# A change to a kernel

A Trainium2 kernel in Tile. Each change is traced through the code before it is run; then its result is given, and at the end why.

## The inputs

From the reference program:

~~~python
kernel_name = 'mk_conv_seq_d2_conv_nchw128_3aed2b'
~~~

The reference program's inputs, by name, type and shape:

~~~text
x: float32 [32, 128, 56, 56]
L0_conv_dw_kernel: float32 [128, 1, 7, 7]
L0_conv_dw_bias: float32 [128]
L0_conv_ln_gamma: float32 [128]
L0_conv_ln_beta: float32 [128]
L0_conv_Wg: float32 [128, 8]
L0_conv_bg: float32 [8]
L0_conv_W1: float32 [8, 128, 512]
L0_conv_b1: float32 [8, 512]
L0_conv_W2: float32 [8, 512, 128]
L0_conv_b2: float32 [8, 128]
L0_conv_layer_scale: float32 [128, 1, 1]
L1_conv_cv1_w: float32 [128, 128]
L1_conv_cv1_b: float32 [128]
L1_conv_dw_w: float32 [128, 1, 3, 3]
L1_conv_bn_g: float32 [128]
L1_conv_bn_b: float32 [128]
L1_conv_bn_m: float32 [128]
L1_conv_bn_v: float32 [128]
L1_conv_ln_g: float32 [128]
L1_conv_ln_b: float32 [128]
L1_conv_in_proj_w: float32 [512, 128]
L1_conv_conv1d_w: float32 [256, 1, 4]
L1_conv_conv1d_b: float32 [256]
L1_conv_x_proj_w: float32 [40, 256]
L1_conv_dt_proj_w: float32 [256, 8]
L1_conv_dt_proj_b: float32 [256]
L1_conv_A_log: float32 [256, 16]
L1_conv_D: float32 [256]
L1_conv_out_proj_w: float32 [128, 256]
L1_conv_cv2_w: float32 [128, 256]
L1_conv_cv2_b: float32 [128]
~~~

## The kernel

This version passes the check below. Parts that the changes do not touch are left out, as marked.

~~~python
import concourse.bass as bass
import concourse.tile as tile
from concourse import mybir
from concourse.masks import make_identity
F32 = mybir.dt.float32
I32 = mybir.dt.int32
AF = mybir.ActivationFunctionType
ALU = mybir.AluOpType
AX = mybir.AxisListType
PSUM = bass.MemoryType.PSUM
DRAM = bass.MemoryType.DRAM
C = 128
RW = C + 2
HW = 56
L = HW * HW
TT = 112
TPI = L // TT
E = 8
FF = 512
KF = FF // 128
GT = 4
DI = 256
DS = 16
DR = 8
DC = 4
XR = DR + 2 * DS
SB = 2
NQ1 = 7
ROWS1 = HW // NQ1
CH1 = L // NQ1
TPC1 = CH1 // TT
POOL_C = (0, 4, 6, 7, 12, 15)
HD = 64
NB0 = 4
TS = 62
TR = 10
def tile_kernel(tc: tile.TileContext, a: dict, out: bass.AP):
    nc = tc.nc
    N = a["x"].shape[0]
    T = N * L
    CAP = int(1.25 * T / E)
    ZR = E * CAP
    COLS = N * TPI
    QB = COLS // 128
    assert CAP % TT == 0
    x_d = a["x"].rearrange("n c h w -> n c (h w)")
    out_d = out.rearrange("n c h w -> n c (h w)")
    with (
        tc.tile_pool(name="dram", bufs=1, space=DRAM) as dram,
        tc.tile_pool(name="dram2", bufs=3, space=DRAM) as dram2,
        tc.tile_pool(name="const", bufs=1) as const,
    ):
        buf_d = dram.tile([E * CAP, RW], F32, name="buf_d")
        res_d = dram.tile([T, C], F32, name="res_d")
        zero = const.tile([TT, 1, RW], F32, name="zero")
        nc.gpsimd.memset(zero, 0.0)
        nc.gpsimd.memset(zero[:, :, C + 1].bitcast(I32), T)
        ident = const.tile([128, 128], F32, name="ident")
        make_identity(nc, ident)
        mean_w = const.tile([128, 128], F32, name="mean_w")
        nc.vector.memset(mean_w, 1.0 / C)
        perm = const.tile([TT, TT], F32, name="perm")
        nc.vector.memset(perm, 0.0)
        for k in (HW - 1, 3 * HW - 1):
            nc.gpsimd.affine_select(
                out=perm, in_=perm, compare_op=ALU.not_equal, fill=1.0, base=-k, pattern=[[1, TT]],
                channel_multiplier=1,
            )
        eps5 = const.tile([128, 1], F32, name="eps5")
        nc.vector.memset(eps5, 1e-5)
        eps6 = const.tile([128, 1], F32, name="eps6")
        nc.vector.memset(eps6, 1e-6)
        def column(v, name):
            t = const.tile([v.shape[0], 1], F32, name=name)
            nc.sync.dma_start(out=t, in_=v.unsqueeze(1))
            return t
        routed = tc.tile_pool(name="route", bufs=1)
        route = routed.__enter__()
        picks = [route.tile([TT, COLS], F32, name=f"pick{k}") for k in range(2)]
        less = route.tile([TT, COLS], F32, name="less")
        first = route.tile([TT, E], F32, name="first")
        for e in range(E):
            nc.vector.memset(first[:, e : e + 1], float(E - e))
        NP = HW // 2
        with (
            tc.tile_pool(name="w1", bufs=1) as wp,
            tc.tile_pool(name="c1", bufs=2) as cp,
            tc.tile_pool(name="pc1", bufs=3, space=PSUM) as pconv,
            tc.tile_pool(name="pi1", bufs=2, space=PSUM) as pin,
            tc.tile_pool(name="po1", bufs=2, space=PSUM) as pot,
            tc.tile_pool(name="pl1", bufs=1, space=PSUM) as plg,
        ):
            wg = wp.tile([C, E], F32, name="wg")
            nc.sync.dma_start(out=wg, in_=a["L0_conv_Wg"])
            def rows(v, n, name):
                t = wp.tile([TT, n], F32, name=name)
                nc.sync.dma_start(out=t, in_=v.partition_broadcast(TT))
                return t
            bg = rows(a["L0_conv_bg"], E, "bg")
            dwb = rows(a["L0_conv_dw_bias"], C, "dwb")
            lng = rows(a["L0_conv_ln_gamma"], C, "lng0")
            lnb = rows(a["L0_conv_ln_beta"], C, "lnb0")
            taps_d = dram.tile([C, TR * TS], F32, name="taps_d")
            toep_d = dram.tile([TT, C, 8, HW], F32, name="toep_d")
            slots2 = [wp.tile([TT, C, NB0 * (NP + 1)], F32, name=f"xc{i}") for i in range(2)]
            xt = wp.tile([C, (HW + 2) * HW], F32, name="xt")
            nc.gpsimd.memset(xt, 0.0)
            taps = xt[:, : TR * TS].rearrange("c (y x) -> c y x", x=TS)
            dwk = a["L0_conv_dw_kernel"].rearrange("c o h w -> (c o) h w")
            for y in range(7):
                nc.sync.dma_start(out=taps[:, 7 - y, 52:59], in_=dwk[:, y, :])
            nc.sync.dma_start(out=taps_d, in_=xt[:, : TR * TS])
            nc.gpsimd.memset(xt[:, :HW], 0.0)
            def fill(b, i):
                n = b * NB0 + i
                nc.sync.dma_start(out=xt[:, HW : HW + L], in_=x_d[n])
                for j0 in range(0, NP + 1, 4):
                    w = min(4, NP + 1 - j0)
                    p = pin.tile([TT, 4, C], F32, name="p_in")
                    for j in range(w):
                        nc.tensor.transpose(p[:, j, :], xt[:, (j0 + j) * TT : (j0 + j + 1) * TT], ident)
                    o = i * (NP + 1) + j0
                    nc.scalar.copy(slots2[b % 2][:, :, o : o + w], p[:, :w, :].rearrange("p j c -> p c j"))
            def conv(b, c0):
                tp = []
                for c in range(c0, c0 + 4, 2):
                    t = cp.tile([TT, 2, 8, HW], F32, name="toep", bufs=5)
                    if b == 0:
                        raw = cp.tile([TT, 2, 8, TS], F32, name="raw", tag="xa", bufs=3)
                        for r in range(2):
                            nc.sync.dma_start(
                                out=raw[r * HW : (r + 1) * HW].rearrange("k c y x -> k c (y x)"),
                                in_=bass.AP(
                                    tensor=taps_d.tensor, offset=c * TR * TS + (1 - r) * TS,
                                    ap=[[1, HW], [TR * TS, 2], [1, 8 * TS]],
                                ),
                            )
                        nc.scalar.copy(t, raw[:, :, :, :HW])
                        nc.gpsimd.dma_start(out=toep_d[:, c : c + 2], in_=t)
                    else:
                        nc.sync.dma_start(out=t, in_=toep_d[:, c : c + 2])
                    tp.append(t)
                s4 = slots2[b % 2][:, c0 : c0 + 4, :].rearrange("p c (i j) -> p c i j", i=NB0)
                pc = pconv.tile([TT, 4, NB0, NP], F32, name="pc")
                for c in range(4):
                    for k, o in enumerate((1, 2, 0, 3)):
                        lo, hi = max(0, 1 - o), min(NP, NP + 2 - o)
                        nc.tensor.matmul(
                            pc[:, c, :, lo:hi], lhsT=tp[c // 2][:, c % 2, 6 - 2 * o : 8 - 2 * o, :],
                            rhs=s4[:, c, :, lo + o - 1 : hi + o - 1], start=k == 0, stop=k == 3,
                        )
                nc.vector.tensor_tensor(
                    s4[:, :, :, :NP].rearrange("p c i j -> p c i j"), pc,
                    dwb[:, c0 : c0 + 4].unsqueeze(2).unsqueeze(3).to_broadcast([TT, 4, NB0, NP]), ALU.add,
                )
            def norm(b, i, q):
# ... lines 157 to 159 left out
                st = cp.tile([TT, w, 6], F32, name="st")
                mv = cp.tile([TT, w, 2], F32, name="mv")
# ... lines 162 to 165 left out
                rs = cp.tile([TT, w], F32, name="rs")
                nc.scalar.activation(rs, mv[:, :, 1], AF.Sqrt, bias=eps6[:TT])
                nc.vector.reciprocal(rs, rs)
                nm = cp.tile([TT, w], F32, name="nm")
                nc.vector.scalar_tensor_tensor(nm, mv[:, :, 0], -1.0, rs, ALU.mult, ALU.mult)
                xa = cp.tile([TT, 2 * 8 * TS], F32, name="xa", bufs=3)[:, : w * C].rearrange("p (j c) -> p j c", c=C)
                for j in range(w):
                    nc.scalar.activation(
                        xa[:, j, :], xv[:, :, j], AF.Identity, bias=nm[:, j : j + 1], scale=rs[:, j : j + 1]
                    )
                nc.gpsimd.tensor_tensor(xa, xa, lng.unsqueeze(1).to_broadcast([TT, w, C]), ALU.mult)
                nc.gpsimd.tensor_tensor(xa, xa, lnb.unsqueeze(1).to_broadcast([TT, w, C]), ALU.add)
                col = (b * NB0 + i) * TPI + q * w
                nc.sync.dma_start(
                    out=res_d[col * TT : (col + w) * TT, :].rearrange("(k p) c -> p k c", p=TT), in_=xa
                )
                pl = plg.tile([TT, w, E], F32, name="p_lg")
                for j0 in range(0, w, 4):
                    g = min(4, w - j0)
                    p = pot.tile([C, 4, TT], F32, name="p_xa")
                    for j in range(g):
                        nc.tensor.transpose(p[:, j, :], xa[:, j0 + j, :], ident[:TT, :TT])
                    xc = cp.tile([C, 4, TT], F32, name="xc_lg")
                    nc.scalar.copy(xc[:, :g, :], p[:, :g, :])
                    for j in range(g):
                        nc.tensor.matmul(pl[:, j0 + j, :], lhsT=xc[:, j, :], rhs=wg, start=True, stop=True)
                if i == 0 and q == 0:
                    lgs[b] = cp.tile([TT, NB0 * TPI, E], F32, name="lg")
                o = i * TPI + q * w
                nc.vector.tensor_tensor(lgs[b][:, o : o + w, :], pl, bg.unsqueeze(1).to_broadcast([TT, w, E]), ALU.add)
            def top2(b):
                n = NB0 * TPI
                big = [TT, n, E]
                cols = slice(b * n, (b + 1) * n)
                lg = lgs.pop(b)
                oh = cp.tile(big, F32, name="oh", bufs=1)
                first_b = first.unsqueeze(1).to_broadcast(big)
                v = cp.tile([TT, 2, n], F32, name="v", bufs=1)
                for k in range(2):
                    nc.vector.tensor_reduce(v[:, k, :], lg, AX.X, ALU.max)
                    nc.vector.tensor_tensor(oh, lg, v[:, k, :].unsqueeze(2).to_broadcast(big), ALU.is_equal)
                    nc.vector.tensor_tensor(oh, oh, first_b, ALU.mult)
                    nc.vector.tensor_reduce(picks[k][:, cols], oh, AX.X, ALU.max)
                    if k == 0:
                        nc.vector.tensor_tensor(
                            oh, first_b, picks[k][:, cols].unsqueeze(2).to_broadcast(big), ALU.is_equal
                        )
                        nc.vector.scalar_tensor_tensor(lg, oh, -3.0e38, lg, ALU.mult, ALU.add)
                nc.vector.tensor_tensor(less[:, cols], v[:, 1, :], v[:, 0, :], ALU.subtract)
            NB = N // NB0
            lgs = {}
            for i in range(NB0):
                fill(0, i)
            for b in range(NB + 1):
                work = []
                for i in range(NB0):
                    if b > 0:
                        work += [(norm, b - 1, i, q) for q in range(4)]
                    if b + 1 < NB:
                        work.append((fill, b + 1, i))
                if b > 0:
                    work.append((top2, b - 1))
                for k in range(C // 4):
                    if b < NB:
                        conv(b, 4 * k)
                    for w in work[k * len(work) // 32 : (k + 1) * len(work) // 32]:
                        w[0](*w[1:])
        buf_t = buf_d.rearrange("(k p) c -> p k c", p=TT)
        for k in range(0, E * CAP // TT, 80):
            nc.sync.dma_start(out=buf_t[:, k : k + 80, :], in_=zero.to_broadcast([TT, 80, RW]))
        with (
            tc.tile_pool(name="rt", bufs=1) as rt,
            tc.tile_pool(name="rs", bufs=2) as rs,
            tc.tile_pool(name="rp", bufs=2, space=PSUM) as rp,
        ):
            ones_tt = rt.tile([TT, TT], F32, name="ones_tt")
            nc.vector.memset(ones_tt, 1.0)
            before = rt.tile([TT, TT], F32, name="before")
            nc.gpsimd.affine_select(
                out=before, in_=ones_tt, compare_op=ALU.is_gt, fill=0.0, base=0,
                pattern=[[1, TT]], channel_multiplier=-1,
            )
            pb = rp.tile([TT, TT], F32, name="p_before", tag="tot")
            nc.tensor.matmul(pb, lhsT=before, rhs=perm, start=True, stop=True)
            half = rt.tile([TT, TT], F32, name="half")
            nc.vector.tensor_copy(half, pb)
            pb = rp.tile([TT, TT], F32, name="p_before", tag="tot")
            nc.tensor.matmul(pb, lhsT=half, rhs=perm, start=True, stop=True)
            nc.vector.tensor_copy(before, pb)
            ones_row = rt.tile([TT, COLS], F32, name="ones_row")
            nc.vector.memset(ones_row, 1.0)
            slots = [route.tile([128, QB, TT], I32, name=f"slot{k}") for k in range(2)]
            gates = [route.tile([128, QB, TT], F32, name=f"gate{k}") for k in range(2)]
            key = rt.tile([TT, E, COLS], F32, name="key")
            m = rt.tile([TT, COLS], F32, name="m")
            w0 = rt.tile([TT, COLS], F32, name="w0")
            w1 = rt.tile([TT, COLS], F32, name="w1")
            nc.scalar.activation(w1, less, AF.Exp)
            nc.vector.tensor_scalar_add(w0, w1, 1.0)
            nc.vector.reciprocal(w0, w0)
            nc.vector.tensor_tensor(w1, w1, w0, ALU.mult)
            nc.vector.tensor_scalar_max(m, w0, 0.5)
            for e in range(E):
                second = rs.tile([TT, COLS], F32, name="second")
                for k, t in enumerate((key[:, e, :], second)):
                    nc.vector.scalar_tensor_tensor(t, picks[k], float(E - e), m, ALU.is_equal, ALU.mult)
                nc.vector.scalar_tensor_tensor(key[:, e, :], key[:, e, :], -0.5, second, ALU.add, ALU.add)
            cnt = rt.tile([TT, E], F32, name="cnt")
            def totals():
                p = rp.tile([TT, E], F32, name="p_tot", tag="tot")
                nc.tensor.matmul(p, lhsT=ones_tt, rhs=cnt, start=True, stop=True)
                return p
            EV = E // 2
            thr = rt.tile([TT, E], F32, name="thr")
            cand = rt.tile([TT, E], F32, name="cand")
            odd = rt.tile([TT, E], F32, name="odd")
            step = rt.tile([TT, E], F32, name="step")
            need = rt.tile([TT, E], F32, name="need")
            nc.vector.memset(need[:, :EV], float(CAP))
            nc.vector.memset(need[:, EV:], float(2 * CAP - T))
            nc.vector.memset(thr, 0.0)
            def count(lim, op, shift):
                nc.vector.tensor_scalar(odd[:, EV:], lim[:, EV:], -(2.0**25), shift, ALU.mult, ALU.add)
                for e in range(EV, E):
                    sign = rs.tile([TT, COLS], F32, name="sign")
                    nc.scalar.activation(
                        sign, key[:, e, :], AF.Sign, bias=odd[:, e : e + 1], scale=2.0**25,
                        accum_out=cnt[:, e : e + 1],
                    )
                for e in range(EV):
                    junk = rs.tile([TT, COLS], F32, name="junk")
                    nc.vector.tensor_scalar(
                        junk, key[:, e, :], lim[:, e : e + 1], None, op, ALU.add, accum_out=cnt[:, e : e + 1]
                    )
            for b in range(1, 25):
                nc.vector.tensor_scalar_add(cand, thr, 2.0**-b)
                count(cand, ALU.is_ge, 1.0)
                nc.vector.tensor_tensor(step, totals(), need, ALU.is_ge)
                nc.vector.scalar_tensor_tensor(thr, step, 2.0**-b, thr, ALU.mult, ALU.add)
            count(thr, ALU.is_gt, -1.0)
            room = rt.tile([TT, E], F32, name="room")
            p = totals()
            nc.vector.tensor_scalar(room[:, :EV], p[:, :EV], -1.0, float(CAP), ALU.mult, ALU.add)
            nc.vector.tensor_scalar(room[:, EV:], p[:, EV:], -0.5, float(CAP - T // 2), ALU.mult, ALU.add)
            PB = min(448, COLS)
            NB = COLS // PB
            assert NB * PB == COLS and NB <= 2
            tots = [[rt.tile([TT, 1 + COLS], F32, name=f"tot{k}_{i}") for i in range(2)] for k in range(2)]
            for k in range(2):
                for i in range(2):
                    nc.vector.memset(tots[k][i][:, 0:1], 0.0)
            masks = [dict() for e in range(E)]
            def mask(e):
                for k, op in enumerate((ALU.is_gt, ALU.is_equal)):
                    t = masks[e][k] = rs.tile([TT, COLS], F32, name=f"mask{k}")
                    nc.vector.tensor_scalar(t, key[:, e, :], thr[:, e : e + 1], None, op)
                    pin = masks[e]["in", k] = rp.tile([TT, NB, 512], F32, name=f"p_in{k}", bufs=1)
                    pall = rp.tile([TT, NB, 512], F32, name="p_all", bufs=1)
                    for j in range(NB):
                        mj = t[:, j * PB : (j + 1) * PB]
                        nc.tensor.matmul(pall[:, j, :PB], lhsT=ones_tt, rhs=mj, start=True, stop=True)
                        nc.tensor.matmul(pin[:, j, :PB], lhsT=before, rhs=mj, start=True, stop=True)
                    nc.scalar.copy(
                        tots[k][e % 2][:, 1:].rearrange("p (j t) -> p j t", j=NB), pall[:, :, :PB]
                    )
            sl = [rt.tile([TT, COLS], F32, name=f"sl{k}") for k in range(2)]
            for k in range(2):
                nc.vector.memset(sl[k], 0.0)
            mask(0)
            for e in range(E):
                if e + 1 < E:
                    mask(e + 1)
                gt, eq = masks[e][0], masks[e][1]
                rk = []
                for k in range(2):
                    r = rs.tile([TT, COLS], F32, name=f"rk{k}")
                    nc.vector.tensor_tensor_scan(r, ones_row, tots[k][e % 2][:, :COLS], 0.0, ALU.mult, ALU.add)
                    rv = r.rearrange("p (j t) -> p j t", j=NB)
                    nc.vector.tensor_tensor(rv, masks[e]["in", k][:, :, :PB], rv, ALU.add)
                    rk.append(r)
                lim = room[:, e : e + 1]
                nc.vector.scalar_tensor_tensor(eq, rk[1], lim, eq, ALU.is_lt, ALU.mult)
                nc.vector.tensor_tensor(gt, gt, eq, ALU.add)
                nc.vector.scalar_tensor_tensor(rk[0], rk[1], lim, rk[0], ALU.min, ALU.add)
                nc.vector.scalar_tensor_tensor(rk[0], rk[0], float(e * CAP - ZR), gt, ALU.add, ALU.mult)
                nc.vector.scalar_tensor_tensor(eq, picks[0], float(E - e), rk[0], ALU.is_equal, ALU.mult)
                nc.vector.tensor_tensor(sl[0], sl[0], eq, ALU.add)
                nc.vector.tensor_tensor(sl[1], sl[1], rk[0], ALU.add)
            nc.vector.tensor_tensor(sl[1], sl[1], sl[0], ALU.subtract)
            for k in range(2):
                nc.vector.tensor_scalar_add(sl[k], sl[k], float(ZR))
            for k, w in enumerate((w0, w1)):
                nc.vector.scalar_tensor_tensor(w, sl[k], float(ZR), w, ALU.is_lt, ALU.mult)
            for q in range(QB):
                for k, w in enumerate((w0, w1)):
                    p = rp.tile([128, 2, TT], F32, name="p_turn", tag="tot")
                    for i, v in enumerate((sl[k], w)):
                        nc.tensor.transpose(p[:, i, :], v[:, q * 128 : (q + 1) * 128], ident[:TT, :TT])
                    nc.vector.tensor_copy(slots[k][:, q, :], p[:, 0, :])
                    nc.scalar.copy(gates[k][:, q, :], p[:, 1, :])
        def apart(i, group):
            inst = i.ins
            tc.declare_no_dep(inst, group=group, reason="the rows differ")
            tc.add_to_no_dep_group(group, inst)
        with tc.tile_pool(name="dispc", bufs=1) as dc, tc.tile_pool(name="disp", bufs=3) as dp:
            backs = []
            for k in range(2):
                bi = dc.tile([128, QB, TT], I32, name=f"bi{k}")
                nc.gpsimd.iota(bi, pattern=[[128 * TT, QB], [1, TT]], base=0, channel_multiplier=TT)
                backs.append(bi)
            last = nc.gpsimd.to_reg(ZR - 1)
            XT = 28
            res_b = res_d[:T, :].rearrange("(q j p) c -> q j p c", j=128, p=TT)
            for q in range(QB):
                for p0 in range(0, TT, XT):
                    for k in range(2):
                        ps = slice(p0, p0 + XT)
                        xg = dp.tile([128, XT, RW], F32, name=f"xg{k}")
                        nc.sync.dma_start(out=xg[:, :, :C], in_=res_b[q, :, ps, :])
                        nc.vector.tensor_copy(xg[:, :, C], gates[k][:, q, ps])
                        nc.vector.tensor_copy(xg[:, :, C + 1].bitcast(I32), backs[k][:, q, ps])
                        for j in range(XT):
                            apart(nc.gpsimd.indirect_dma_start(
                                out=buf_d[:, :],
                                out_offset=bass.IndirectOffsetOnAxis(ap=slots[k][:, q, p0 + j : p0 + j + 1], axis=0),
                                in_=xg[:, j, :], in_offset=None, bounds_check=last, oob_is_err=False,
                            ), "scatter")
        routed.__exit__(None, None, None)
        with (
            tc.tile_pool(name="ew", bufs=2) as ew,
            tc.tile_pool(name="eb", bufs=3) as eb,
            tc.tile_pool(name="ept", bufs=2, space=PSUM) as ept,
            tc.tile_pool(name="eph", bufs=3, space=PSUM) as eph,
            tc.tile_pool(name="epy", bufs=2, space=PSUM) as epy,
        ):
            lsr = ew.tile([128, C], F32, name="lsr", bufs=1)
            nc.sync.dma_start(
                out=lsr, in_=a["L0_conv_layer_scale"].rearrange("c a b -> (c a b)").partition_broadcast(128)
            )
            todo = []
            def products(e, tiles, xb, xc, w1t, w2t, b1t, b2t):
                rows = sum(tiles)
                hh = eb.tile([128, KF, GT * 128], F32, name="hh")
                for k in range(KF):
                    ph = eph.tile([128, GT * 128], F32, name="ph")
                    nc.tensor.matmul(
                        ph[:, :rows], lhsT=w1t[:, k * 128 : (k + 1) * 128], rhs=xc[:, :rows], start=True, stop=True
                    )
                    nc.scalar.activation(hh[:, k, :rows], ph[:, :rows], AF.Gelu, bias=b1t[:, k : k + 1])
                py = epy.tile([128, GT, C], F32, name="py")
                for j, n in enumerate(tiles):
                    for k in range(KF):
                        nc.tensor.matmul(
                            py[:n, j, :], lhsT=hh[:, k, j * 128 : j * 128 + n], rhs=w2t[:, k, :],
                            start=k == 0, stop=k == KF - 1,
                        )
                ys = eb.tile([128, GT, C], F32, name="ys", bufs=6)
                for j, m, n in wholes(tiles):
                    nc.vector.tensor_tensor(
                        ys[:n, j:m, :], py[:n, j:m, :], b2t[:n].unsqueeze(1).to_broadcast([n, m - j, C]), ALU.add
                    )
                    nc.vector.tensor_tensor(
                        ys[:n, j:m, :], ys[:n, j:m, :], xb[:n, j:m, C : C + 1].to_broadcast([n, m - j, C]), ALU.mult
                    )
                for j, n in enumerate(tiles):
                    apart(nc.gpsimd.indirect_dma_start(
                        out=res_d[:, :],
                        out_offset=bass.IndirectOffsetOnAxis(ap=xb[:n, j, C + 1 : C + 2].bitcast(I32), axis=0),
                        in_=ys[:n, j, :], in_offset=None, bounds_check=last, oob_is_err=False, compute_op=ALU.add,
                    ), f"back{e}")
            def wholes(tiles):
                runs = []
                for j, n in enumerate(tiles):
                    if runs and runs[-1][2] == n:
                        runs[-1][1] = j + 1
                    else:
                        runs.append([j, j + 1, n])
                return runs
            last = nc.gpsimd.to_reg(T - 1)
            for e in range(E):
                w1t = ew.tile([C, FF], F32, name="w1t")
                nc.sync.dma_start(out=w1t, in_=a["L0_conv_W1"][e])
                w2t = ew.tile([128, KF, C], F32, name="w2t")
                nc.sync.dma_start(out=w2t, in_=a["L0_conv_W2"][e].rearrange("(k p) d -> p k d", p=128))
                b1t = ew.tile([128, KF], F32, name="b1t")
                nc.sync.dma_start(out=b1t, in_=a["L0_conv_b1"][e].rearrange("(k p) -> p k", p=128))
                nc.vector.tensor_tensor(w2t, w2t, lsr.unsqueeze(1).to_broadcast([128, KF, C]), ALU.mult)
                b2t = ew.tile([128, C], F32, name="b2t")
                nc.sync.dma_start(out=b2t, in_=a["L0_conv_b2"][e].partition_broadcast(128))
                nc.vector.tensor_tensor(b2t, b2t, lsr, ALU.mult)
                for i0 in range(0, CAP, GT * 128):
                    rows = min(GT * 128, CAP - i0)
                    tiles = [min(128, rows - j) for j in range(0, rows, 128)]
                    xb = eb.tile([128, GT, RW], F32, name="xb", bufs=10)
                    for j, m, n in wholes(tiles):
                        r0 = e * CAP + i0 + j * 128
                        nc.sync.dma_start(
                            out=xb[:n, j:m, :],
                            in_=buf_d[r0 : r0 + (m - j) * n, :].rearrange("(k p) c -> p k c", p=n),
                        )
                    pt = ept.tile([C, GT * 128], F32, name="ept")
                    for j, n in enumerate(tiles):
                        nc.tensor.transpose(pt[:, j * 128 : j * 128 + n], xb[:n, j, :C], ident[:n, :n])
                    xc = eb.tile([C, GT * 128], F32, name="xc")
                    nc.scalar.copy(xc[:, :rows], pt[:, :rows])
                    if todo:
                        products(*todo.pop())
                    todo.append((e, tiles, xb, xc, w1t, w2t, b1t, b2t))
            products(*todo.pop())
        with (
            tc.tile_pool(name="w3", bufs=1) as wp,
            tc.tile_pool(name="p3", bufs=2, space=PSUM) as pmm,
        ):
            def mm_tile(name):
                return pmm.tile([128, 512], F32, name=name, tag="mm")
            def load(v, shape, name, pool=wp):
                t = pool.tile(shape, F32, name=name)
                nc.sync.dma_start(out=t, in_=v)
                return t
            def halves(v, name, pool=wp):
                return load(v.rearrange("(h p) -> p h", p=128), [128, 2], name, pool)
            cv1t = load(a["cv1_wT"], [C, C], "cv1t")
            cv1b = column(a["L1_conv_cv1_b"], "cv1b")
            def turned(v, t):
                for h in range(2):
                    nc.sync.dma_start(
                        out=t[h * HD : (h + 1) * HD],
                        in_=v[h * 128 : (h + 1) * 128].rearrange("(r d) k -> d r k", r=2),
                    )
            xpt = wp.tile([128, 2, XR], F32, name="xpt")
# ... lines 496 to 499 left out
            c1b3 = wp.tile([128, 2, 1], F32, name="c1b")
# ... lines 501 to 503 left out
            aneg = wp.tile([128, 2, DS], F32, name="aneg")
# ... lines 505 to 516 left out
            bnt = wp.tile([128, 2, 2], F32, name="bnt")
            for k in range(2):
                for r in range(2):
                    for j, v in enumerate((bbi, bsc)):
                        nc.scalar.copy(bnt[k * HD : (k + 1) * HD, r, j : j + 1], v[r * HD : (r + 1) * HD, :])
            wk = wp.tile([C, DC, DI], F32, name="wk")
            wz = wp.tile([C, DI], F32, name="wz")
            wo = wp.tile([128, 2, C], F32, name="wo")
            dd = wp.tile([128, 2, 128], F32, name="dd")
            dwd = wp.tile([C, 9, C], F32, name="dwd1")
            cv1c = wp.tile([C, C], F32, name="cv1c")
            cv1cb = wp.tile([C, 1], F32, name="cv1cb")
            zb = wp.tile([128, 2], F32, name="zb")
            early = wp.tile([DC - 1, DI], F32, name="early")
            with tc.tile_pool(name="w3t", bufs=1) as wt:
# ... lines 532 to 534 left out
                dcol = wt.tile([128, 2, 1], F32, name="dcol")
# ... lines 536 to 538 left out
                row = wt.tile([C, 1], F32, name="row")
                nc.vector.tensor_reduce(row, cv1t, AX.X, ALU.add)
                nc.vector.tensor_scalar_mul(row, row, -1.0 / C)
                nc.vector.tensor_scalar(cv1c, cv1t, row, None, ALU.add)
                p = mm_tile("p_mb")
                nc.tensor.matmul(p[:, 0:1], lhsT=mean_w, rhs=cv1b, start=True, stop=True)
                nc.vector.tensor_tensor(cv1cb, cv1b, p[:, 0:1], ALU.subtract)
                gb = wt.tile([128, 2, C], F32, name="gb")
                nc.sync.dma_start(out=gb[:, 0, :], in_=a["L1_conv_ln_g"].partition_broadcast(128))
                nc.sync.dma_start(out=gb[:, 1, :], in_=a["L1_conv_ln_b"].partition_broadcast(128))
                inp = wt.tile([128, 4, C], F32, name="inp")
# ... lines 550 to 553 left out
                junk = wt.tile([128, 4, C], F32, name="junk")
                wb = wt.tile([128, 4], F32, name="wb")
                nc.vector.tensor_tensor(junk, inp, gb[:, 1:2, :].to_broadcast([128, 4, C]), ALU.mult)
                nc.vector.tensor_reduce(wb, junk, AX.X, ALU.add)
                nc.vector.tensor_tensor(inp, inp, gb[:, 0:1, :].to_broadcast([128, 4, C]), ALU.mult)
                wm = wt.tile([128, 4], F32, name="wm")
                nc.vector.tensor_reduce(wm, inp, AX.X, ALU.add)
                nc.vector.tensor_scalar_mul(wm, wm, 1.0 / C)
                nc.vector.tensor_tensor(inp, inp, wm.unsqueeze(2).to_broadcast([128, 4, C]), ALU.subtract)
                nc.vector.tensor_copy(zb, wb[:, 2:4])
                c1w = wt.tile([128, 2, DC], F32, name="c1w")
                turned(a["L1_conv_conv1d_w"].rearrange("i o k -> i (o k)"), c1w)
                miss = wt.tile([128, 2, DC], F32, name="miss")
                nc.vector.tensor_tensor(miss, c1w, wb[:, 0:2].unsqueeze(2).to_broadcast([128, 2, DC]), ALU.mult)
                for k in range(1, DC):
                    nc.vector.tensor_tensor(miss[:, :, k], miss[:, :, k], miss[:, :, k - 1], ALU.add)
                nc.vector.tensor_tensor(c1b, c1b, miss[:, :, DC - 1], ALU.add)
                p = mm_tile("p_ms")
                for h in range(2):
# ... lines 573 to 576 left out
                    nc.tensor.transpose(p[: DC - 1, h * 128 : (h + 1) * 128], junk[:, h, : DC - 1], ident)
                nc.scalar.copy(early, p[: DC - 1, :DI])
                for k in range(DC + 1):
                    p = mm_tile("p_wk")
                    for h in range(2):
                        if k < DC:
                            s = wt.tile([128, C], F32, name="inx_s", bufs=2)
# ... lines 584 to 586 left out
                        nc.tensor.transpose(p[:, h * 128 : (h + 1) * 128], s, ident)
                    nc.scalar.copy(wk[:, k, :] if k < DC else wz, p[:, :DI])
                cvgt = load(a["cv2_wT"][C:, :], [C, C], "cvgt", wt)
                wop = load(a["L1_conv_out_proj_w"], [C, DI], "wop", wt)
                p = mm_tile("p_wo")
                for h in range(2):
# ... lines 593 to 595 left out
                    )
                nc.scalar.copy(wo.rearrange("p h c -> p (h c)"), p[:, :DI])
            layer1(locals())
def layer1(s):
# ... lines 600 to 603 left out
    G = N * NQ1
# ... lines 605 to 607 left out
    with (
        tc.tile_pool(name="l1", bufs=1) as one,
        tc.tile_pool(name="l2", bufs=2) as two,
        tc.tile_pool(name="l3", bufs=3) as three,
        tc.tile_pool(name="pda", bufs=1, space=PSUM) as pda,
        tc.tile_pool(name="py3", bufs=1, space=PSUM) as pyp,
    ):
        dts = [one.tile([128, 2, W1], F32, name=f"dt{i}") for i in range(2)]
        for t in dts:
            nc.vector.memset(t[:, :, 0:1], 1e30)
        das = [pda.tile([128, 1024], F32, name=f"da{i}")[:, 512 - W1 : 512 + W1] for i in range(2)]
        dbs = [one.tile([128, 2 * W1], F32, name=f"db{i}") for i in range(DS)]
        dbv = [t.rearrange("p (h t) -> p h t", h=2) for t in dbs]
        for t in dbv:
            nc.gpsimd.memset(t[:, :, 0:1], 0.0)
        zeros3 = one.tile([128, DC - 1], F32, name="zeros")
        nc.vector.memset(zeros3, 0.0)
        zeros = zeros3[:, :2]
        half3 = one.tile([TT, TPC1], F32, name="half3")
        nc.vector.memset(half3, 1.5)
        xhs = [one.tile([C, ROWS1 + 2, HW + 2], F32, name=f"xh{i}") for i in range(3)]
        for t in xhs:
            nc.vector.memset(t, 0.0)
        def fetch(g):
            n, q = divmod(g, NQ1)
            d = st[g]
            t0 = n * L + q * CH1
            d["x1"] = three.tile([C, CH1], F32, name="x1", bufs=5)
            nc.sync.dma_start(out=d["x1"], in_=x_d[n, :, q * CH1 : (q + 1) * CH1])
            d["yg"] = two.tile([TT, TPC1, C], F32, name="yg")
            nc.sync.dma_start(
                out=d["yg"], in_=res_d[t0 : t0 + CH1, :].rearrange("(j p) c -> p j c", p=TT)
            )
        def moe_pe(g):
            d = st[g]
            yg = d.pop("yg")
            d["p_moe"] = p = mm_tile("p_moe")
            nc.tensor.matmul(p[:, :CH1], lhsT=ident, rhs=d["x1"], start=True, stop=False)
            for j in range(TPC1):
                nc.tensor.matmul(
                    p[:, j * TT : (j + 1) * TT], lhsT=yg[:, j, :], rhs=perm, start=False, stop=j == TPC1 - 1
                )
        def moe_act(g):
            d = st[g]
            nc.scalar.copy(d["x1"], d.pop("p_moe")[:, :CH1])
        def cv1_pe(g, name, w):
            d = st[g]
            d[name] = p = mm_tile(name)
            nc.tensor.matmul(p[:, :CH1], lhsT=s[w], rhs=d["x1"], start=True, stop=True)
        def cv1_act(g):
            n, q = divmod(g, NQ1)
            d = st[g]
            xh = d["xh"] = xhs[g % 3]
            nc.scalar.activation(
                xh[:, 1 : ROWS1 + 1, 1 : HW + 1], d.pop("p_cv1")[:, :CH1].rearrange("p (r w) -> p r w", w=HW),
                AF.Identity, bias=s["cv1b"],
            )
        def edges_act(g):
            n, q = divmod(g, NQ1)
            xh = st[g]["xh"]
            if q > 0:
                last = st[g - 1]["xh"]
                nc.scalar.copy(last[:, ROWS1 + 1, 1 : HW + 1], xh[:, 1, 1 : HW + 1])
                nc.scalar.copy(xh[:, 0, 1 : HW + 1], last[:, ROWS1, 1 : HW + 1])
            else:
                nc.gpsimd.memset(xh[:, 0, 1 : HW + 1], 0.0)
            if q == NQ1 - 1:
                nc.gpsimd.memset(xh[:, ROWS1 + 1, 1 : HW + 1], 0.0)
        def sq_act(g):
            d = st[g]
            sq = d["sq"] = one.tile([C, CH1], F32, name="sq")
            nc.scalar.activation(sq, d.pop("p_cvc")[:, :CH1], AF.Square, bias=s["cv1cb"])
        def var_pe(g):
            d = st[g]
            sq = d.pop("sq")
            d["p_var"] = p = mm_tile("p_var")
            for j in range(TPC1):
                nc.tensor.matmul(
                    p[:TT, j : j + 1], lhsT=sq[:, j * TT : (j + 1) * TT], rhs=mean_w[:, 0:1], start=True, stop=True
                )
        def rstd_act(g):
            d = st[g]
            d["v"] = two.tile([TT, TPC1], F32, name="v")
            nc.scalar.activation(d["v"], d.pop("p_var")[:TT, :TPC1], AF.Identity, bias=eps5[:TT])
            d["r"] = two.tile([TT, TPC1], F32, name="r")
            nc.scalar.activation(d["r"], d["v"], AF.Ln)
            nc.scalar.activation(d["r"], d["r"], AF.Exp, scale=-0.5)
        def rstd_pool(g):
            d = st[g]
            v, r = d.pop("v"), d["r"]
            w = two.tile([TT, TPC1], F32, name="rw")
            nc.gpsimd.tensor_tensor(w, r, r, ALU.mult)
            nc.gpsimd.tensor_tensor(w, w, v, ALU.mult)
            nc.gpsimd.tensor_scalar(w, w, -0.5, 1.5, ALU.mult, ALU.add)
            nc.gpsimd.tensor_tensor(r, r, w, ALU.mult)
        def bc_pe(g):
            d = st[g]
            r = d.pop("r")
            d["p_bc"] = p = mm_tile("p_bc")
            for j in range(TPC1):
                nc.tensor.matmul(
                    p[:, j * TT : (j + 1) * TT], lhsT=r[:, j : j + 1].to_broadcast([TT, 128]),
                    rhs=ident[:TT, :TT], start=True, stop=True,
                )
        def te_dve(g):
            d = st[g]
            te = d["te"] = two.tile([C, DC - 1 + CH1], F32, name="te")
            nc.vector.tensor_tensor(
                te[:, DC - 1 :].rearrange("p (r w) -> p r w", w=HW), d["xh"][:, 1 : ROWS1 + 1, 1 : HW + 1],
                d.pop("p_bc")[:, :CH1].rearrange("p (r w) -> p r w", w=HW), ALU.mult,
            )
        def te_act(g):
            last = zeros3 if g % NQ1 == 0 else st[g - 1]["te"][:, CH1:]
            nc.scalar.copy(st[g]["te"][:, : DC - 1], last)
        def xm_pe(g, h):
            d = st[g]
# ... lines 724 to 731 left out
            if first:
                nc.tensor.matmul(
                    p[:, : DC - 1], lhsT=s["early"][:, hs], rhs=ident[: DC - 1, : DC - 1], start=False, stop=True
                )
        def silus(g):
            if g < G:
                d = st[g]
                xm = d["xm"] = two.tile([128, 2, CH1], F32, name="xm")
                zs = d["zs"] = three.tile([128, 2, CH1], F32, name="zs")
# ... lines 741 to 759 left out
        def px_pe(g):
            d = st[g]
            d["p_x"] = p = mm_tile("p_x")
            for h in range(2):
                nc.tensor.matmul(
                    p[:XR, :CH1], lhsT=s["xpt"][:, h, :], rhs=d["xm"][:, h, :], start=h == 0, stop=h == 1
                )
        def px_act(g):
            d = st[g]
            xd = d["xd"] = two.tile([XR, CH1], F32, name="xd")
            nc.scalar.copy(xd, d.pop("p_x")[:XR, :CH1])
            bc_d = d["bc_d"] = s["dram2"].tile([XR, CH1], F32, name="bc_d")
            nc.sync.dma_start(out=bc_d[DR:, :], in_=xd[DR:, :])
        def dt_pe(g, h):
            d = st[g]
            d[f"p_dt{h}"] = p = mm_tile("p_dt")
            nc.tensor.matmul(
                p[:, :CH1], lhsT=s["dtt"][:, h * 128 : (h + 1) * 128], rhs=d["xd"][:DR, :], start=True, stop=True
            )
        def sp_abs(g, h):
            d = st[g]
            if h == 0:
                for name in ("e", "m"):
                    d[name] = one.tile([128, 2, CH1], F32, name=f"sp_{name}")
            p = d.pop(f"p_dt{h}")[:, :CH1]
            b = s["dtb"][:, h : h + 1]
            nc.scalar.activation(d["e"][:, h, :], p, AF.Abs, bias=b)
            nc.scalar.activation(d["m"][:, h, :], p, AF.Relu, bias=b)
        def sp_exp(g):
            d = st[g]
            nc.scalar.activation(d["e"], d["e"], AF.Exp, scale=-1.0)
        def sp_one(g):
            d = st[g]
            d["u"] = one.tile([128, 2, CH1], F32, name="sp_u")
            nc.scalar.add(d["u"], d["e"], 1.0)
        def sp_w(g):
            d = st[g]
            d["w"] = one.tile([128, 2, CH1], F32, name="sp_w")
            nc.scalar.activation(d["w"], d["u"], AF.Identity, bias=1.0, scale=-1.0)
        def sp_ln(g):
            d = st[g]
            nc.scalar.activation(d["u"], d["u"], AF.Ln)
        def sp_pe(g, names):
            d = st[g]
            for name in names:
                if name == "w":
                    d["p_sp"] = [mm_tile("p_sp") for r in range(2)]
                tiles(d["p_sp"], lambda rs, h: ident[rs, rs], d.pop(name), name == "w", name == "u")
        def sp_act(g, r):
            d = st[g]
            if r == 0:
                d["dt"] = dts[g % 2]
            nc.scalar.copy(d["dt"][:, r, 1:], d["p_sp"][r][:, :CH1])
        def du_pool(g):
            d = st[g]
            d["du"] = two.tile([128, 2, W1], F32, name="du")[:, :, 1:]
            nc.gpsimd.tensor_tensor(d["du"], d["dt"][:, :, 1:], d["xm"], ALU.mult)
        def lt_pe(g, ts):
            d = st[g]
            if ts[0] == 0:
                d["p_l"] = [mm_tile("p_l") for r in range(2)]
            R = ROWS1 // 2
            for t in ts:
                dy, dx = divmod(t, 3)
                for r in range(2):
                    rs = slice(r * HD, (r + 1) * HD)
                    for k in range(2):
                        nc.tensor.matmul(
                            d["p_l"][r][k * HD : (k + 1) * HD, : CH1 // 2], lhsT=s["dwd"][rs, t, rs],
                            rhs=d["xh"][rs, dy + k * R : dy + (k + 1) * R, dx : dx + HW], start=t == 0, stop=t == 8,
                        )
        def lt_act(g, r):
            d = st[g]
            if r == 0:
                d["lt"] = two.tile([C, CH1], F32, name="lt")
            lt, p = d["lt"], d["p_l"][r]
            rs = slice(r * HD, (r + 1) * HD)
            for k in range(2):
                ks = slice(k * HD, (k + 1) * HD)
                nc.scalar.activation(
                    lt[rs, k * CH1 // 2 : (k + 1) * CH1 // 2], p[ks, : CH1 // 2], AF.Identity,
                    bias=s["bnt"][ks, r, 0:1], scale=s["bnt"][ks, r, 1:2],
                )
        def yz_dve(g):
            d = st[g]
            d["yz"] = one.tile([128, 2, CH1], F32, name="yz")
            nc.vector.tensor_tensor(d["yz"], d.pop("py")[:, :, :CH1], d.pop("zs"), ALU.mult)
        def tiles(ps, lhsT, rhs, start, stop):
            for r in range(2):
                rs = slice(r * HD, (r + 1) * HD)
                for h in range(2):
                    nc.tensor.matmul(
                        ps[r][h * HD : (h + 1) * HD, :CH1], lhsT=lhsT(rs, h), rhs=rhs[rs, h, :],
                        start=start, stop=stop,
                    )
        def py(g):
            return [st[g]["py"][:, r, :] for r in range(2)]
        def dd_pe(g):
            d = st[g]
            d["py"] = pyp.tile([128, 2, 512], F32, name="py3")
            tiles(py(g), lambda rs, h: s["dd"][rs, h, rs], d["xm"], True, False)
        def out_pe(g):
            d = st[g]
            d["p_out"] = p = mm_tile("p_out")
            nc.tensor.matmul(p[:, :CH1], lhsT=ident, rhs=d.pop("x1"), start=True, stop=False)
            nc.tensor.matmul(p[:, :CH1], lhsT=s["cvlt"], rhs=d.pop("lt"), start=False, stop=False)
            yz = d.pop("yz")
            for r in range(2):
                nc.tensor.matmul(p[:, :CH1], lhsT=s["wo"][:, r, :], rhs=yz[:, r, :], start=False, stop=r == 1)
        def out_act(g):
            n, q = divmod(g, NQ1)
            ot = two.tile([C, CH1], F32, name="ot")
            nc.scalar.activation(ot, st[g].pop("p_out")[:, :CH1], AF.Identity, bias=s["cv2b"])
            nc.sync.dma_start(out=out_d[n, :, q * CH1 : (q + 1) * CH1], in_=ot)
        def bc_load(u, which):
            g, i = divmod(u, DS)
            if i % SB == 0:
                t = three.tile([128, SB, CH1], F32, name=which)
                r = DR + i + (DS if which == "cb" else 0)
                nc.sync.dma_start(out=t, in_=st[g]["bc_d"][r : r + SB, :].partition_broadcast(128))
                for k in range(SB):
                    units[u + k][which] = t[:, k, :].unsqueeze(1).to_broadcast([128, 2, CH1])
        def db_pool(u):
            g, i = divmod(u, DS)
            nc.gpsimd.tensor_tensor(dbv[i][:, :, 1:], st[g]["du"], units[u].pop("bb"), ALU.mult)
        def exp_act(u):
            g, i = divmod(u, DS)
            da = das[u % 2]
            for h in range(2):
                nc.scalar.activation(
                    da[:, h * W1 : (h + 1) * W1], st[g]["dt"][:, h, :], AF.Exp, scale=s["aneg"][:, h, i : i + 1]
                )
        def scan_dve(u):
            i = u % DS
            w = units[u]
            da = das[u % 2]
            hs = three.tile([128, 2 * W1], F32, name="hs", bufs=2) if i in POOL_C else da
            nc.vector.tensor_tensor_scan(hs, da, dbs[i], 0.0, ALU.mult, ALU.add)
            w["hs"] = hs.rearrange("p (h t) -> p h t", h=2)
        def cmul(u, eng):
            w = units[u]
            w["prod"] = three.tile([128, 2, CH1], F32, name="prod", bufs=5)
            eng.tensor_tensor(w["prod"], w["hs"][:, :, 1:], w.pop("cb"), ALU.mult)
        def carry_act(u):
            g, i = divmod(u, DS)
            hs = units[u].pop("hs")
            last = zeros if g % NQ1 == NQ1 - 1 else hs[:, :, CH1]
            nc.scalar.copy(dbv[i][:, :, 0], last)
        def sum_pe(u):
            g, i = divmod(u, DS)
            tiles(py(g), lambda rs, h: ident[rs, rs], units[u].pop("prod"), False, i == DS - 1)
        U = DS * G
        work = {}
        def at(off, fn, *args):
            for g in range(G):
                work.setdefault(DS * g + off, []).append((fn, g) + args)
# ... lines 916 to 954 left out
        def valid(u):
            return 0 <= u < U
        with tc.manual_schedule():
            for t in range(-40, U + 24):
# ... lines 959 to 967 left out
                if valid(t - 1) and (t - 1) % DS in POOL_C:
                    cmul(t - 1, nc.gpsimd)
                if valid(t - 1):
                    carry_act(t - 1)
# ... lines 972 to 988 left out
_TRANSPOSED = {
# ... lines 990 to 995 left out
_REPLACED = ("L1_conv_cv1_w", "L1_conv_x_proj_w", "L1_conv_dt_proj_w", "L1_conv_cv2_w")
def kernel(**inputs):
# ... lines 998 to 1002 left out
    for k in _REPLACED:
        del host[k]
    nc = bacc.Bacc("TRN2", target_bir_lowering=False, num_devices=1)
    arrays, args = {}, {}
    for name, v in host.items():
        v = np.ascontiguousarray(v)
        arrays[f"in_{name}"] = v
        args[name] = nc.dram_tensor(f"in_{name}", v.shape, mybir.dt.from_np(v.dtype), kind="ExternalInput").ap()
    shape = host["x"].shape
    out = nc.dram_tensor("out_0", shape, F32, kind="ExternalOutput").ap()
# ... lines 1013 to 1017 left out
~~~

## The check

Each version is built for the chip and then run in the instruction-level simulator with its race detector on. The run must end, and the outputs must be finite and agree with the reference within bounds. A version can fail by a data race, a semaphore race, a deadlock, NaN or inf, wrong values, a read of memory that it has not written, or a refusal by the build. The simulator fills memory that was never written with NaN and refuses most reads of bytes that still belong to an earlier tile. Tile gives a tile its slot at its first write; tiles of one tag take their slots in the order in which the code first writes them, while other ready work may be reordered; a deadlock over slots is found when the kernel is built. The race detector takes semaphore waits and drains, with what follows from them, as order. Queue order serves between TensorE's matmuls and transposes, except in the row-tile case below; on another engine it does not order a compute instruction's write after an earlier compute instruction's read, whatever the distance. It also counts as data races, when nothing orders them, two engines on one PSUM bank and 32-partition quadrant, reads included; two matmuls from different row tiles of one tiling mode into one bank and quadrant; and two Pool instructions in which different Q7 cores both read or both write the same 16 partitions, the cores being counted from each operand's start partition. A wait on an engine's compute instruction covers its earlier compute instructions. Most reads of SBUF or PSUM bytes last written under another tensor's name are refused, padding included.

## Change 1, to the kernel above

~~~diff
--- before.py
+++ after.py
@@ -50,7 +50,7 @@
         tc.tile_pool(name="dram2", bufs=3, space=DRAM) as dram2,
         tc.tile_pool(name="const", bufs=1) as const,
     ):
-        buf_d = dram.tile([E * CAP, RW], F32, name="buf_d")
+        buf_d = dram.tile([E * CAP + 128, RW], F32, name="buf_d")
         res_d = dram.tile([T, C], F32, name="res_d")
         zero = const.tile([TT, 1, RW], F32, name="zero")
         nc.gpsimd.memset(zero, 0.0)
@@ -230,7 +230,7 @@
                         conv(b, 4 * k)
                     for w in work[k * len(work) // 32 : (k + 1) * len(work) // 32]:
                         w[0](*w[1:])
-        buf_t = buf_d.rearrange("(k p) c -> p k c", p=TT)
+        buf_t = buf_d[: E * CAP].rearrange("(k p) c -> p k c", p=TT)
         for k in range(0, E * CAP // TT, 80):
             nc.sync.dma_start(out=buf_t[:, k : k + 80, :], in_=zero.to_broadcast([TT, 80, RW]))
         with (
@@ -356,12 +356,18 @@
                 nc.vector.tensor_scalar_add(sl[k], sl[k], float(ZR))
             for k, w in enumerate((w0, w1)):
                 nc.vector.scalar_tensor_tensor(w, sl[k], float(ZR), w, ALU.is_lt, ALU.mult)
+            lane_i = rt.tile([128, 1], I32, name="lane_i")
+            nc.gpsimd.iota(lane_i, pattern=[[0, 1]], base=0, channel_multiplier=1)
+            lane = rt.tile([128, 1], F32, name="lane")
+            nc.vector.tensor_copy(lane, lane_i)
             for q in range(QB):
                 for k, w in enumerate((w0, w1)):
                     p = rp.tile([128, 2, TT], F32, name="p_turn", tag="tot")
                     for i, v in enumerate((sl[k], w)):
                         nc.tensor.transpose(p[:, i, :], v[:, q * 128 : (q + 1) * 128], ident[:TT, :TT])
-                    nc.vector.tensor_copy(slots[k][:, q, :], p[:, 0, :])
+                    spare = rs.tile([128, TT], F32, name="spare")
+                    nc.vector.tensor_scalar(spare, p[:, 0, :], float(ZR), lane, ALU.is_equal, ALU.mult)
+                    nc.vector.tensor_tensor(slots[k][:, q, :], p[:, 0, :], spare, ALU.add)
                     nc.scalar.copy(gates[k][:, q, :], p[:, 1, :])
         def apart(i, group):
             inst = i.ins
@@ -373,7 +379,6 @@
                 bi = dc.tile([128, QB, TT], I32, name=f"bi{k}")
                 nc.gpsimd.iota(bi, pattern=[[128 * TT, QB], [1, TT]], base=0, channel_multiplier=TT)
                 backs.append(bi)
-            last = nc.gpsimd.to_reg(ZR - 1)
             XT = 28
             res_b = res_d[:T, :].rearrange("(q j p) c -> q j p c", j=128, p=TT)
             for q in range(QB):
@@ -388,7 +393,7 @@
                             apart(nc.gpsimd.indirect_dma_start(
                                 out=buf_d[:, :],
                                 out_offset=bass.IndirectOffsetOnAxis(ap=slots[k][:, q, p0 + j : p0 + j + 1], axis=0),
-                                in_=xg[:, j, :], in_offset=None, bounds_check=last, oob_is_err=False,
+                                in_=xg[:, j, :], in_offset=None,
                             ), "scatter")
         routed.__exit__(None, None, None)
         with (
~~~

### Trace

1. The diff, hunk by hunk.
 - `buf_d` grows from `E * CAP` to `E * CAP + 128` DRAM rows.
 - `buf_t` is now a view of the first `E * CAP` rows, so the zero fill covers those only.
 - New tiles `lane_i` (I32) and `lane` (F32), both [128, 1] in pool `rt`.
 - The cast `tensor_copy(slots...)` becomes two Vector instructions through a new tile `spare` [128, TT] in pool `rs` (two slots). Both read PSUM tile `p`, tag "tot".
 - The register `last = to_reg(ZR - 1)` of the dispatch block goes.
 - The scatter loses `bounds_check=last, oob_is_err=False`. Its group "scatter" through `apart` stays.

2. Sizes. `L` = 3136, `TPI` = 28, and `COLS` = 28N. The asserts and `QB = COLS // 128` fit N = 32: `COLS` = 896, `QB` = 7, `T` = 100352, `CAP` = 15680, `ZR` = 125440. N is the first dimension of `x`, which the input list gives as 32. The new buffer then has 125568 rows of 520 bytes. The new SBUF is two one-element columns plus 2 x 448 bytes per partition, which is small growth.

3. Is the zero fill still whole? 125440 / 112 = 1120 chunks, in steps of 80: k = 0, 80, ..., 1040, which is 14 DMAs ending exactly at 1120. The view has 125440 rows, so `rearrange("(k p) c -> p k c", p=TT)` divides. With the old name the count would have been 125568 / 112, not whole, and the slice avoids that. The 128 tail rows receive no zeros. The expert loop reads `buf_d[r0 : r0 + (m - j) * n, :]`. Its highest row is 7 * 15680 + 15680 = 125440, exclusive, so no read reaches the tail. The unwritten tail therefore cannot carry NaN forward.

4. `lane`: the iota with `pattern=[[0, 1]]` and `channel_multiplier=1` gives the partition number 0..127. The Vector copy casts it to F32, exact. `lane_i` is written by Pool, then read by Vector under the same tile name, so Tile supplies the wait. `lane` is written before the q loop reads it. Both uses are on 128 partitions, starting at partition 0.

5. The arithmetic for slots. Before the turn, `tensor_scalar_add(sl[k], sl[k], float(ZR))`. A kept token has `rk[0]` = rank + e * CAP - ZR, so `sl` becomes its row below ZR. A dropped one has 0 from the multiplication by `gt`, so `sl` = 125440 exactly. For `sl[1]` the subtraction of `sl[0]` from the total gives the same two cases. All these integers lie below 2^24, within exact fp32.
 `spare` = (p == ZR) * lane, so a dropped token at partition 5 gets 5 and a kept one gets 0. `slots` = p + spare gives 125445 for the dropped one and leaves the kept one alone. The largest index is 125440 + 127 = 125567, the last row of the new buffer. Removing the bounds check thus causes no out-of-range access: every index is inside.

6. Operands. `tensor_scalar` reads one PSUM tensor, one immediate and one [128, 1] pointer scalar; the Trainium skill, "VectorE: DVE Perf Modes", allows a constant or a per-partition operand as scalar. `tensor_tensor` reads one PSUM tensor and one SBUF tensor; the PSUM page's limit of one tensor input from PSUM is kept. The output is I32 in SBUF, as the former cast was. Tensor and scalar SBUF operands start at partition 0, so the two-quadrant hang does not arise.

7. Neighbours on PSUM. `p` [128, 2, 112] F32 is 896 bytes, one bank. Vector now reads `p[:, 0, :]` twice while Scalar reads `p[:, 1, :]` in the same bank. Does this collide? Tile tracks whole banks of a tensor between engines and serialises them, so an added Vector read only lengthens the chain. The next `p_turn` in the same slot waits for release after all readers. `spare` is written by one Vector instruction and read by the next; Tile emits that wait. With two slots, the third `spare` write waits on the first one's reader, which is already issued: no cycle.

8. The weights. `scalar_tensor_tensor(w, sl[k], float(ZR), w, ALU.is_lt, ALU.mult)` runs on `sl` before the spare offsets, so gates of dropped tokens remain zero. Dropped tokens contribute nothing in the expert loop anyway, since their rows are not read. Values look unchanged.

9. Destinations inside one scatter. DMA (q, k, p0 + j) takes one index per partition, 128 in all. Kept rows are distinct ranks. Dropped rows are ZR + partition, distinct by partition. No index repeats within one DMA, which is what the per-lane offset achieves.

10. Destinations across scatters. The question is whether the statement behind `tc.declare_no_dep(inst, group=group, reason="the rows differ")` still holds. Take k = 1, q = 0, p0 = 0: j = 0 writes partition 5's row to slots[1][5, 0, 0], and j = 1 to slots[1][5, 0, 1]. If both tokens are dropped, both DMAs write row 125445. Formerly index 125440 exceeded ZR - 1 = 125439 and was skipped, so dropped tokens wrote nothing and the claim was true.

11. How often does it occur? There are 2T = 200704 choices and E * CAP = 125440 rows, so at least 75264 choices are dropped on any input. They fall into 128 spare rows: on average at least 588 writers each. The total number of scatters is 2 * QB * TT = 1568, each writing a given spare row at most once. Repetition is unavoidable by counting alone.

12. Does anything order two such writes? Both are issued from `nc.gpsimd`. The group removes the output dependency between them, so neither waits for the other's completion. The Trainium skill, "DMA: Bandwidth & Descriptors", states that two DMAs through the same engine or queue are not ordered in their writes, and that only the completion semaphore gives order. The source tile `xg` has three slots per tag; its reuse makes a load wait for the 28 scatters of an older tile, so only scatters several tiles apart are ordered. Within the 28 of one tile no such wait exists: all read the same `xg{k}` and write `buf_d`. Among those 28, a partition with two dropped tokens in neighbouring scatters is enough. By the average, 75264 drops over 1568 * 128 = 200704 places is a rate of at least 0.375, so about 10 in 28 for a typical tile and partition.

13. Does harmlessness of the garbage matter? The spare rows are never read, so outputs would be right. The check, however, counts two accesses to the same DRAM bytes that nothing orders, writes included. The earlier version needed the detector to accept overlapping `buf_d[:, :]` outputs, which fits rows resolved at run time; then spare rows overlap. If instead it exempts declared groups, the fault would not show. That leaves some doubt.

14. Other places. The later `last = nc.gpsimd.to_reg(T - 1)` is separate and still set before the expert scatters, so the removed register has no other reader. Expert loads still depend on the scatters through `buf_d`. The "back" indices come from rows below ZR only.

15. Forecast: indices, values, space and operands close. The one open fault is the write-after-write on rows 125440..125567 between scatters that the "scatter" group leaves unordered. It arises by counting on every input, so a data race in DRAM is expected, with a pass only if the detector spares such groups.

Verdict before the run: it fails with a data race (chance of passing: 25 in 100).

### Result

The version failed with a data race.

~~~text
RaceCondition: Single-core race (core 0)
WRITE(buf_d_62) without proper synchronization with prior op WRITE(buf_d_62) that updates DMASW0_49 to 144, but this WRITE only waited on DMASW0_49 >= 128. Both are SDMA packets (numbered per (queue, engine) ring, over the whole run, in the order their producers registered them): prior is packet #64 on SWDGE queue 0 (qPoolDynamic) engine 0; current is packet #65 on SWDGE queue 0 (qPoolDynamic) engine 0: same ring (engine 0), but no packet from #64 up to (not including) #65 carries DMB or WB, and a bit on the later packet itself orders nothing before it. Remedy: DMB or WB on the earlier packet  [cut]
Prior Instruction I-15560 :  PL DMACopy wait:S[DVE_49]>=2918 out=[dt.float32@buf_d_62_set:[[130, 125568], [1, 130]]] in=[dt.float32@xg0_15554_set:[[3640, 128], [1, 130]], dt.int32@slot0_14570_set:[[784, 128], [1, 1]], R[Pool_last_index_15558]] queue=qPoolDynamic mode=Copy oob_is_err=True cce_op=AluOpType.bypass single_packet=False ant_dge_precooked=False  update:S[DMASW0_49]+=16
Current Instruction I-15563 :  PL DMACopy wait:S[DMASW1_49]>=128 out=[dt.float32@buf_d_62_set:[[130, 125568], [1, 130]]] in=[dt.float32@xg0_15554_set+130:[[3640, 128], [1, 130]], dt.int32@slot0_14570_set+1:[[784, 128], [1, 1]], R[Pool_last_index_15561]] queue=qPoolDynamic mode=Copy oob_is_err=True cce_op=AluOpType.bypass single_packet=False ant_dge_precooked=False  update:S[DMASW1_49]+=16
~~~

## Trying a fix

Steps 10 to 12 found this: I-15560 and I-15563 are the j = 0 and j = 1 scatters from `xg0`. The second waits for DMASW0_49 >= 128, not 144, so packets #64 and #65 are unordered. The message is cut. Each dropped choice needs its own row.

~~~diff
--- before.py
+++ after.py
@@ -51,5 +51,5 @@
         tc.tile_pool(name="const", bufs=1) as const,
     ):
-        buf_d = dram.tile([E * CAP + 128, RW], F32, name="buf_d")
+        buf_d = dram.tile([E * CAP + 2 * T, RW], F32, name="buf_d")
         res_d = dram.tile([T, C], F32, name="res_d")
         zero = const.tile([TT, 1, RW], F32, name="zero")
@@ -357,7 +357,7 @@
             for k, w in enumerate((w0, w1)):
                 nc.vector.scalar_tensor_tensor(w, sl[k], float(ZR), w, ALU.is_lt, ALU.mult)
-            lane_i = rt.tile([128, 1], I32, name="lane_i")
-            nc.gpsimd.iota(lane_i, pattern=[[0, 1]], base=0, channel_multiplier=1)
-            lane = rt.tile([128, 1], F32, name="lane")
+            lane_i = rt.tile([128, 2 * QB, TT], I32, name="lane_i")
+            nc.gpsimd.iota(lane_i, pattern=[[128 * TT, 2 * QB], [128, TT]], base=0, channel_multiplier=1)
+            lane = rt.tile([128, 2 * QB, TT], F32, name="lane")
             nc.vector.tensor_copy(lane, lane_i)
             for q in range(QB):
@@ -367,5 +367,7 @@
                         nc.tensor.transpose(p[:, i, :], v[:, q * 128 : (q + 1) * 128], ident[:TT, :TT])
                     spare = rs.tile([128, TT], F32, name="spare")
-                    nc.vector.tensor_scalar(spare, p[:, 0, :], float(ZR), lane, ALU.is_equal, ALU.mult)
+                    nc.vector.scalar_tensor_tensor(
+                        spare, p[:, 0, :], float(ZR), lane[:, 2 * q + k, :], ALU.is_equal, ALU.mult
+                    )
                     nc.vector.tensor_tensor(slots[k][:, q, :], p[:, 0, :], spare, ALU.add)
                     nc.scalar.copy(gates[k][:, q, :], p[:, 1, :])
~~~

Spare offsets become 128 * ((2 * q + k) * TT + t) + partition, all distinct, from 0 to 200703, so "the rows differ" holds again. The last index is 326143, inside 326144 rows and exact in fp32. The two `lane` tiles take 12544 bytes per partition, which likely fits beside the other tiles. `buf_d` grows to about 170 MB of DRAM; a size limit there is the main remaining risk. Chance of passing: 88 in 100.

The patched version passed the check.

The run confirms that distinct spare rows clear the race, and that the larger `buf_d` and the two `lane` tiles fit the build and the simulator; the patched version was not run on a chip. The patch cures the fault: the scatters stay unordered among themselves and the bounds check stays out. It gives up compactness, with 2 * T = 200704 spare rows in place of 128. A row for each dropped choice is enough but not strictly needed, as the try put it: scatters that a wait orders could share a spare row. The printed code shows no other place to mend.

## Why change 1 failed

The deciding rule, from the Trainium skill, "DMA: Bandwidth & Descriptors", is that one ring does not order two writes; a wait on the earlier DMA's completion does. In the original kernel `bounds_check=last, oob_is_err=False` skipped index 125440, so "the rows differ" held. A chip's outputs would not suffer: expert loads stop before row 125440, so the contested bytes are never read.

The trace in hindsight. Steps 10 to 12 decided it: shared spare rows, then a removed dependency, then unordered DMA writes. One clause of step 12 is too broad: "only scatters several tiles apart are ordered". The second scatter itself has a wait on DMASW1_49, likely for earlier DMAs that count on that semaphore, so scatters that share a DMASW semaphore are probably ordered even within one tile; neighbours on different semaphores, as here, are not.

Step 2 took N = 32, and the 125568 rows in the message agree with it. Step 13's doubt, whether the detector "exempts declared groups", is settled: it does not exempt them. The patched version shows that this detector accepts the same declaration when the rows really differ.

To carry over. When a scatter's skipped indices are replaced by spare rows, check that the spare rows differ not just within one DMA but also between any two scatters that no completion wait orders; declaring scatters independent takes such waits away.
